# A change to a kernel

A Trainium2 kernel in raw Bass. Each change is traced through the code before it is run; then its result is given, and at the end why.

## The inputs

From the reference program:

~~~python
kernel_name = 'mk_seq_postln_d1_jaxref_r8_a4fd52'
_drawn_inputs = setup_inputs
def setup_inputs(seed: int=0):
    np.random.seed(seed)
    _w = jnp.asarray
    def _L0_attn_setup():
        import jax, jax.numpy as jnp
        import numpy as np
        NUM_HEADS = 16
        EPS = 1e-06
        CHUNK = 128
        key = jax.random.key(seed)
        ks = jax.random.split(key, 6)
        B, T, E = (4, 256, 128)
        s = 0.02
        x = jax.random.normal(ks[0], (B, T, E), jnp.float32)
        Wq = jax.random.normal(ks[1], (E, E), jnp.float32) * s
        Wk = jax.random.normal(ks[2], (E, E), jnp.float32) * s
        Wv = jax.random.normal(ks[3], (E, E), jnp.float32) * s
        Wp = jax.random.normal(ks[4], (E, E), jnp.float32) * s
        bp = jnp.zeros((E,), jnp.float32)
        return {'x': x, 'Wq': Wq, 'Wk': Wk, 'Wv': Wv, 'Wp': Wp, 'bp': bp}
    _L0_attn_in = _L0_attn_setup()
    def _L0_ffn_setup():
        import jax, jax.numpy as jnp
        import numpy as np
        DIM = 128
        def _reference_tuple_inner(x, W_r, W_k, W_v, mu_r, mu_k):
            B, T, C = x.shape
            x_prev = jnp.concatenate([jnp.zeros((B, 1, C), x.dtype), x[:, :-1, :]], axis=1)
            xr = mu_r * x + (1.0 - mu_r) * x_prev
            xk = mu_k * x + (1.0 - mu_k) * x_prev
            r = jax.nn.sigmoid(jnp.einsum('btc,dc->btd', xr, W_r))
            k = jnp.einsum('btc,dc->btd', xk, W_k)
            k_act = jnp.square(jax.nn.relu(k))
            out = r * jnp.einsum('btc,dc->btd', k_act, W_v)
            new_state = x[:, -1, :]
            return (out, new_state)
        key = jax.random.key(seed)
        ks = jax.random.split(key, 6)
        B, T, C = (8, 256, DIM)
        x = jax.random.normal(ks[0], (B, T, C), dtype=jnp.float32)
        s = 1.0 / np.sqrt(C)
        W_r = jax.random.uniform(ks[1], (C, C), jnp.float32, -s, s)
        W_k = jax.random.uniform(ks[2], (C, C), jnp.float32, -s, s)
        W_v = jax.random.uniform(ks[3], (C, C), jnp.float32, -s, s)
        mu_r = jax.random.uniform(ks[4], (C,), jnp.float32)
        mu_k = jax.random.uniform(ks[5], (C,), jnp.float32)
        return {'x': x, 'W_r': W_r, 'W_k': W_k, 'W_v': W_v, 'mu_r': mu_r, 'mu_k': mu_k}
    _L0_ffn_in = _L0_ffn_setup()
    _d = {'L0_attn_x': _L0_attn_in['x'], 'L0_attn_Wq': _L0_attn_in['Wq'], 'L0_attn_Wk': _L0_attn_in['Wk'], 'L0_attn_Wv': _L0_attn_in['Wv'], 'L0_attn_Wp': _L0_attn_in['Wp'], 'L0_attn_bp': _L0_attn_in['bp'], 'L0_ffn_W_r': _L0_ffn_in['W_r'], 'L0_ffn_W_k': _L0_ffn_in['W_k'], 'L0_ffn_W_v': _L0_ffn_in['W_v'], 'L0_ffn_mu_r': _L0_ffn_in['mu_r'], 'L0_ffn_mu_k': _L0_ffn_in['mu_k']}
    _x0 = _d['L0_attn_x']
    _d['L0_attn_x'] = jax.random.normal(jax.random.fold_in(jax.random.key(seed), 1), (16, 512, 128), dtype=_x0.dtype)
    del _x0
    return _d
def setup_inputs(seed=0):
    import zlib
    import numpy as np
    out = dict(_drawn_inputs(seed))
    spreads = {'L0_attn_bp': (0.0, 0.1)}
    factors = {'L0_attn_Wq': 8.0,
     'L0_attn_Wk': 8.0,
     'L0_attn_Wv': 8.0,
     'L0_attn_Wp': 8.0,
     'L0_ffn_W_r': 3.154,
     'L0_ffn_mu_r': 6.231}
    for name, (base, spread) in spreads.items():
        noise = np.random.default_rng([zlib.crc32(name.encode()), seed]).standard_normal(out[name].shape)
        drawn = base * np.exp(spread * noise) if base else spread * noise
        out[name] = jnp.asarray(drawn.astype(out[name].dtype))
    for name, factor in factors.items():
        out[name] = (out[name] * factor).astype(out[name].dtype)
    return out
~~~

## The kernel

This version passes the check below.

~~~python
import concourse.bass as bass
from concourse import mybir
from contextlib import ExitStack
F32 = mybir.dt.float32
ALU = mybir.AluOpType
ACT = mybir.ActivationFunctionType
def postln_block_kernel(nc, x, Wq, Wk, Wv, Wp, bp, W_r, W_k, W_v, mu_r, mu_k, out):
    B, T, E = x.shape
    H, D = 16, 8
    C = 32
    G = J = 4
    TT = T // E
    NB = E // C
    NCH = T // C
    V1 = D + 1
    GV = J * V1
    HV = H * V1
    LAST = 4
    DEN_EPS, LN_EPS = 1e-6, 1e-5
    DMA = 16
    assert E == 128 and H * D == E and T == TT * E and G * J == H
    with ExitStack() as ctx:
        def sb(name, shape):
            return ctx.enter_context(nc.sbuf_tensor(name, shape, F32))
        def ps(name, shape):
            return ctx.enter_context(nc.psum_tensor(name, shape, F32))
        def sem(name):
            return ctx.enter_context(nc.semaphore(name))
        ident = sb("ident", [E, E])
        causal = sb("causal", [E, C])
        head_of_group = sb("head_of_group", [E, J])
        state_mask = sb("state_mask", [E, GV])
        restart = sb("restart", [E, GV, NCH // 2])
        minus_half = sb("minus_half", [E, 2 * TT])
        bias_row = sb("bias_row", [E, E])
        mu = sb("mu", [E, 2])
        one_minus_mu = sb("one_minus_mu", [E, 2])
        w_in = sb("w_in", [E, 7, E])
        wp_in = sb("wp_in", [E, E])
        wT = sb("wT", [E, 7, E])
        WQ, WK, WV, WP, WR, WFK, WFV = range(7)
        MU_R, MU_K = range(2)
        x_sb = sb("x_sb", [E, 2, TT, E])
        xT = sb("xT", [E, T])
        e_z = sb("e_z", [E, 2, T])
        r_z = sb("r_z", [E, 2, T])
        phiT = sb("phiT", [E, 2, 2, T])
        q_by_j = sb("q_by_j", [E, J, T])
        q_bd = sb("q_bd", [E, H, T])
        k_tok = sb("k_tok", [E, TT, E])
        v_bd = sb("v_bd", [E, 2, TT, NB, HV])
        A_sb = sb("A_sb", [E, TT, H, C])
        state = sb("state", [E, 2, GV, NCH // 2])
        state_own = sb("state_own", [E, NCH, GV])
        state_bd = sb("state_bd", [E, G, NCH - 1, GV])
        den = sb("den", [E, 2 * C])
        rden = sb("rden", [E, 2 * C])
        y = sb("y", [E, T])
        yT = sb("yT", [E, T])
        xb = sb("xb", [E, 2, TT, E])
        z1 = sb("z1", [E, TT, E])
        x1 = sb("x1", [E, 2, TT, E])
        x1T = sb("x1T", [E, T + 1])
        mu_x = sb("mu_x", [E, 2, T])
        mixed = sb("mixed", [E, 2, T])
        th = sb("th", [E, TT, E])
        k_relu = sb("k_relu", [E, T])
        k_act = sb("k_act", [E, T])
        rk = sb("rk", [E, TT, E])
        z2 = sb("z2", [E, 2, TT, E])
        stats = sb("stats", [E, 2 * TT, 6])
        moments = sb("moments", [E, 5, 2 * TT])
        var = sb("var", [E, 2 * TT])
        rstd = sb("rstd", [E, 2 * TT])
        shift = sb("shift", [E, 2 * TT])
        o_sb = sb("o_sb", [E, 2, TT, E])
        pA = ps("pA", [E, 2, H, C])
        pZ = ps("pZ", [E, 2, T])
        pW = ps("pW", [E, 4, T])
        def tiles(bank):
            return pW[:, bank, :].rearrange("p (t f) -> p t f", t=TT)
        pXT, pX1T, pKT, pV, pWP, pF = pW[:, 0, :], pW[:, 0, :], tiles(0), tiles(1), tiles(2), tiles(3)
        pK, pR = pW[:, 2, :], tiles(3)
        pK_last, pR_last = pZ[:, 1, :], pZ[:, 0, :].rearrange("p (t f) -> p t f", t=TT)
        pAV = pW[:, 1:3, 0:2 * HV].rearrange("p k (t b n) -> p k t b n", t=2, b=NB)
        def w_ps_view(half):
            return pA[:, half, :, :].rearrange("p h c -> p (h c)").rearrange("p (k f) -> p k f", k=4)
        KVH = GV * NCH // 2
        pKV = pZ[:, :, 0:KVH].rearrange("p k (n t b) -> p k t b n", t=TT // 2, b=NB)
        IDENT_DONE = 2
        HEADS_DONE = 3 + 2 * (E // C)
        CONSTS = 8 + 5 * (E // C)
        Q_POOL, Q_ACT = H // 4, 3 * H // 4
        qkv_loaded, w_loaded, wp_permuted, pool_setup = sem("qkv_loaded"), sem("w_loaded"), sem("wp_permuted"), sem("pool_setup")
        w_ps, w_ready, dve_setup = sem("w_ps"), sem("w_ready"), sem("dve_setup")
        v_bd_zeroed, q_bd_zeroed, state_bd_zeroed = sem("v_bd_zeroed"), sem("q_bd_zeroed"), sem("state_bd_zeroed")
        x_in, out_done, q_bd_in, state_bd_in = sem("x_in"), sem("out_done"), sem("q_bd_in"), sem("state_bd_in")
        xT_ps, z_ps, v_ps, kT_ps, A_ps = sem("xT_ps"), sem("z_ps"), sem("v_ps"), sem("kT_ps"), sem("A_ps")
        av_ps, kv_ps, wp_ps, x1T_ps = sem("av_ps"), sem("kv_ps"), sem("wp_ps"), sem("x1T_ps")
        r_ps, k_ps, f_ps = sem("r_ps"), sem("k_ps"), sem("f_ps")
        xT_ready, z_read, v_ready, q_by_j_act = sem("xT_ready"), sem("z_read"), sem("v_ready"), sem("q_by_j_act")
        k_tok_ready, x1T_ready, th_ready = sem("k_tok_ready"), sem("x1T_ready"), sem("th_ready")
        relu_ready, o_ready = sem("relu_ready"), sem("o_ready")
        phi_ready, A_masked, den_ready = sem("phi_ready"), sem("A_masked"), sem("den_ready")
        q_by_j_dve = sem("q_by_j_dve")
        rden_ready, y_ready, yT_ready, state_ready = sem("rden_ready"), sem("y_ready"), sem("yT_ready"), sem("state_ready")
        mixed_ready, z1_ready = sem("mixed_ready"), sem("z1_ready")
        stats1_ready, stats2_ready = sem("stats1_ready"), sem("stats2_ready")
        moments_ready, var_ready, shift_ready = sem("moments_ready"), sem("var_ready"), sem("shift_ready")
        x1_ready, rk_ready = sem("x1_ready"), sem("rk_ready")
        xb_ready, state_own_ready, k_act_ready = sem("xb_ready"), sem("state_own_ready"), sem("k_act_ready")
        z2_ready, rstd_ready = sem("z2_ready"), sem("rstd_ready")
        last_tiles_ready = sem("last_tiles_ready")
        def wait(eng, s, value):
            if not isinstance(value, int) or value > 0:
                eng.wait_ge(s, value)
        def held(eng, value):
            if not isinstance(value, int):
                eng.compute_val(value)
            return value
        FIRST_LOOPED = LAST + 1
        LOOP_END = B - 1
        DRAINED = B + 1
        assert (LOOP_END - FIRST_LOOPED) % 2 == 0
        def all_steps(eng, step, last_steps):
            for i in range(FIRST_LOOPED):
                step(i, i % 2, lambda lag, i=i: 0 <= i - lag < B)
            with eng.Fori(0, (LOOP_END - FIRST_LOOPED) // 2) as pair:
                for k in range(2):
                    step(pair * 2 + (FIRST_LOOPED + k), (FIRST_LOOPED + k) % 2, lambda lag: True)
            for i in range(LOOP_END, DRAINED):
                step(i, i % 2, lambda lag, i=i: 0 <= i - lag < B)
            last_steps()
        FIRST, SECOND, BOTH = slice(0, TT), slice(TT, 2 * TT), slice(0, 2 * TT)
        LAST_ROUNDS = {(B - 2, 1): B - 2, (B - 3, 2): B - 1, (B - 1, 1): B, (B - 2, 2): B + 1, (B - 1, 2): B + 2}
        def round_of(n, norm):
            return LAST_ROUNDS.get((n, norm), n + norm - 1) if isinstance(n, int) else n + (norm - 1)
        block = ctx.enter_context(nc.Block())
        @block.sync
        def _(sp):
            weights = tuple(enumerate((Wq, Wk, Wv, Wp, W_r, W_k, W_v)))
            sp.dma_start(x_sb[:, 0, :, :], x[0, :, :].rearrange("(t p) f -> p t f", p=E)).then_inc(x_in, DMA)
            for k, w in weights[:3]:
                sp.dma_start(w_in[:, k, :], w[:, :]).then_inc(qkv_loaded, DMA)
            for k, w in weights[3:]:
                sp.dma_start(w_in[:, k, :], w[:, :]).then_inc(w_loaded, DMA)
            sp.dma_start(bias_row[:, :], bp.rearrange("(a f) -> a f", a=1).broadcast_to([E, E])).then_inc(w_loaded, DMA)
            sp.dma_start(mu[:, 0:1], mu_r.rearrange("(f a) -> f a", a=1)).then_inc(w_loaded, DMA)
            sp.dma_start(mu[:, 1:2], mu_k.rearrange("(f a) -> f a", a=1)).then_inc(w_loaded, DMA)
            def store(n, par):
                row, done, stored = held(sp, n), held(sp, n + 1), held(sp, DMA * n)
                held(sp, n * (T * E) * 4)
                wait(sp, out_done, stored)
                sp.wait_ge(o_ready, done)
                sp.dma_start(out[row, :, :].rearrange("(t p) f -> p t f", p=E),
                             o_sb[:, par, :, :]).then_inc(out_done, DMA)
            def step(i, par, live):
                if live(1):
                    n, own = held(sp, i - 1), held(sp, i)
                    if not live(2):
                        sp.wait_ge(state_bd_zeroed, 1)
                    wait(sp, av_ps, n)
                    sp.wait_ge(state_own_ready, own)
                    for g in range(G):
                        sp.dma_start(state_bd[C * g:C * g + C, g, :, :],
                                     state_own[C * g:C * g + C, 0:NCH - 1, :]).then_inc(state_bd_in, DMA)
                if live(4):
                    store(i - 4, par)
                if live(-1):
                    n, used = held(sp, i + 1), held(sp, i)
                    held(sp, (i + 1) * (T * E) * 4)
                    wait(sp, xb_ready, used)
                    wait(sp, xT_ps, n)
                    sp.dma_start(x_sb[:, (par + 1) % 2, :, :],
                                 x[n, :, :].rearrange("(t p) f -> p t f", p=E)).then_inc(x_in, DMA)
                if live(0):
                    used, ready = held(sp, TT * i), held(sp, i + 1)
                    if not live(1):
                        sp.wait_ge(q_bd_zeroed, 3)
                    wait(sp, A_ps, used)
                    sp.wait_ge(q_by_j_act, ready)
                    sp.wait_ge(q_by_j_dve, ready)
                    for g in range(G):
                        sp.dma_start(q_bd[C * g:C * g + C, J * g:J * g + J, :],
                                     q_by_j[C * g:C * g + C, :, :]).then_inc(q_bd_in, DMA)
            def last_steps():
                for n in range(B - 3, B):
                    if n == B - 1:
                        sp.wait_ge(last_tiles_ready, 1)
                    store(n, n % 2)
            all_steps(sp, step, last_steps)
            sp.wait_ge(out_done, DMA * B)
        @block.gpsimd
        def _(pool):
            done = [0]
            def alone(ins):
                done[0] += 1
                ins.then_inc(pool_setup, 1)
                pool.wait_ge(pool_setup, done[0])
            def select(t, rows, compare, fill, base, pattern, step):
                alone(nc.gpsimd.affine_select(out=t[rows, :], in_=t[rows, :], compare_op=compare, fill=fill,
                                              base=base, pattern=pattern, channel_multiplier=step))
            quadrants = [slice(C * q, C * q + C) for q in range(E // C)]
            alone(nc.gpsimd.memset(ident[:, :], 0.0))
            select(ident, slice(0, E), ALU.not_equal, 1.0, 0, [[-1, E]], 1)
            alone(nc.gpsimd.memset(head_of_group[:, :], 1.0))
            for rows in quadrants:
                select(head_of_group, rows, ALU.is_ge, 0.0, 0, [[-D, J]], 1)
                select(head_of_group, rows, ALU.is_ge, 0.0, D - 1, [[D, J]], -1)
            assert done[0] == HEADS_DONE
            nc.gpsimd.memset(q_bd[:, 0:Q_POOL, :], 0.0).then_inc(q_bd_zeroed, 1)
            alone(nc.gpsimd.memset(state_mask[:, :], 1.0))
            for rows in quadrants:
                select(state_mask, rows, ALU.is_ge, 0.0, 0, [[-D, J], [0, V1]], 1)
                select(state_mask, rows, ALU.is_ge, 0.0, D - 1, [[D, J], [0, V1]], -1)
            alone(nc.gpsimd.memset(causal[:, :], 1.0))
            for rows in quadrants:
                select(causal, rows, ALU.is_ge, 0.0, 0, [[1, C]], -1)
            alone(nc.gpsimd.memset(minus_half[:, :], -0.5))
            alone(nc.gpsimd.memset(restart[:, :, :], 1.0))
            alone(nc.gpsimd.memset(restart[:, :, 0:1], 0.0))
            assert done[0] == CONSTS
            def second_residual(n, p):
                pool.wait_ge(rk_ready, n + 1)
                wait(pool, o_ready, n - 1)
                nc.gpsimd.tensor_tensor(z2[:, p, :, :], rk[:, :, :], x1[:, p, :, :], ALU.add).then_inc(z2_ready, 1)
            def inverse_deviation(m, cols, first_used, second_used):
                pool.wait_ge(var_ready, m + 1)
                wait(pool, x1_ready, first_used)
                wait(pool, o_ready, second_used)
                nc.gpsimd.tensor_tensor(rstd[:, cols], var[:, cols], minus_half[:, cols],
                                        ALU.pow).then_inc(rstd_ready, 1)
            def step(i, par, live):
                if live(4):
                    second_residual(i - 4, par)
                if live(3):
                    inverse_deviation(i - 3, BOTH if live(4) else FIRST, i - 3, i - 4)
                if live(1):
                    n = i - 1
                    if not live(2):
                        pool.wait_ge(w_loaded, 7 * DMA)
                    pool.wait_ge(state_ready, 3 * (n + 1))
                    wait(pool, state_bd_in, G * DMA * n)
                    nc.gpsimd.tensor_tensor(state_own[:, :, :].rearrange("p (k c) n -> p k c n", k=2),
                                            state[:, :, :, :].rearrange("p k n c -> p k c n"),
                                            state_mask[:, :].unsqueeze(1).unsqueeze(1).broadcast_to([E, 2, NCH // 2, GV]),
                                            ALU.mult).then_inc(state_own_ready, 1)
                if live(1):
                    n, p = i - 1, (par - 1) % 2
                    pool.wait_ge(xT_ps, n + 1)
                    wait(pool, z1_ready, n - 1)
                    nc.gpsimd.tensor_tensor(xb[:, p, :, :], x_sb[:, p, :, :],
                                            bias_row[:, :].unsqueeze(1).broadcast_to([E, TT, E]),
                                            ALU.add).then_inc(xb_ready, 1)
                if live(3):
                    n = i - 3
                    pool.wait_ge(relu_ready, n + 1)
                    wait(pool, f_ps, n)
                    nc.gpsimd.tensor_tensor(k_act[:, :], k_relu[:, :], k_relu[:, :], ALU.mult).then_inc(k_act_ready, 1)
            def last_steps():
                inverse_deviation(round_of(B - 2, 1), FIRST, B - 2, 0)
                second_residual(B - 3, (B - 3) % 2)
                inverse_deviation(round_of(B - 3, 2), SECOND, 0, B - 3)
                inverse_deviation(round_of(B - 1, 1), FIRST, B - 1, 0)
                inverse_deviation(round_of(B - 2, 2), SECOND, 0, B - 2)
                inverse_deviation(round_of(B - 1, 2), SECOND, 0, B - 1)
            all_steps(pool, step, last_steps)
        @block.scalar
        def _(act):
            def second_norm(n, par, tiles_of_row=range(TT)):
                act.wait_ge(shift_ready, round_of(n, 2) + 1)
                wait(act, out_done, DMA * (n - 1))
                for t in tiles_of_row:
                    last = nc.scalar.activation(o_sb[:, par, t, :], z2[:, par, t, :], ACT.Identity,
                                                bias=shift[:, TT + t:TT + t + 1], scale=rstd[:, TT + t:TT + t + 1])
                last.then_inc(o_ready, 1)
            def mix_input_k(n):
                act.wait_ge(x1T_ps, n + 1)
                wait(act, mixed_ready, 2 * n)
                nc.scalar.activation(x1T[:, 1:T + 1], pX1T, ACT.Copy)
                nc.scalar.activation(mu_x[:, MU_K, :], pX1T, ACT.Copy, scale=mu[:, MU_K:MU_K + 1]).then_inc(x1T_ready, 1)
            def mix_input_r():
                nc.scalar.activation(mu_x[:, MU_R, :], pX1T, ACT.Copy, scale=mu[:, MU_R:MU_R + 1]).then_inc(x1T_ready, 1)
            def relu_k(n, k):
                act.wait_ge(k_ps, n + 1)
                wait(act, k_act_ready, n)
                nc.scalar.activation(k_relu[:, :], k, ACT.Relu).then_inc(relu_ready, 1)
            def tanh_r(n, r):
                act.wait_ge(r_ps, n + 1)
                wait(act, rk_ready, n)
                nc.scalar.activation(th[:, :, :], r, ACT.Tanh, scale=0.5).then_inc(th_ready, 1)
            def step(i, par, live):
                if live(0):
                    n = i
                    act.wait_ge(xT_ps, n + 1)
                    wait(act, v_ps, n)
                    nc.scalar.activation(xT[:, :], pXT, ACT.Copy).then_inc(xT_ready, 1)
                if not live(1) and live(0):
                    act.wait_ge(w_ps, 1)
                    nc.scalar.activation(wT[:, 0:3, :], w_ps_view(0)[:, 0:3, :], ACT.Copy).then_inc(w_ready, 1)
                    nc.scalar.activation(q_bd[:, Q_POOL:Q_ACT, :],
                                         ident[:, 0:1].unsqueeze(2).broadcast_to([E, Q_ACT - Q_POOL, T]),
                                         ACT.Copy, scale=0.0).then_inc(q_bd_zeroed, 1)
                if live(4):
                    second_norm(i - 4, par)
                if live(3):
                    mix_input_k(i - 3)
                    mix_input_r()
                if live(0):
                    n = i
                    act.wait_ge(z_ps, n + 1)
                    wait(act, phi_ready, n)
                    nc.scalar.activation(e_z[:, :, :], pZ[:, :, :], ACT.Exp)
                    nc.scalar.activation(r_z[:, :, :], pZ[:, :, :], ACT.Relu).then_inc(z_read, 1)
                if live(3):
                    relu_k(i - 3, pK)
                if live(0):
                    n = i
                    if not live(1):
                        act.wait_ge(v_bd_zeroed, 1)
                    act.wait_ge(v_ps, n + 1)
                    wait(act, av_ps, n - 1)
                    for b in range(NB):
                        rows = slice(C * b, C * b + C)
                        last = nc.scalar.activation(
                            v_bd[rows, par, :, b, :].rearrange("p t (h e) -> p t h e", e=V1)[:, :, :, 0:D],
                            pV[rows, :, :].rearrange("p t (h e) -> p t h e", e=D), ACT.Copy)
                    last.then_inc(v_ready, 1)
                if live(3):
                    tanh_r(i - 3, pR)
                if not live(1) and live(0):
                    act.wait_ge(w_ps, 2)
                    nc.scalar.activation(wT[:, 3:6, :], w_ps_view(1)[:, 0:3, :], ACT.Copy)
                    nc.scalar.activation(wT[:, 6, :], w_ps_view(1)[:, 3, :], ACT.Copy, scale=0.5).then_inc(w_ready, 1)
                    act.wait_ge(w_loaded, 7 * DMA)
                if live(0):
                    n = i
                    act.wait_ge(kT_ps, n + 1)
                    wait(act, kv_ps, n)
                    nc.scalar.activation(k_tok[:, :, :], pKT, ACT.Copy).then_inc(k_tok_ready, 1)
                if live(0):
                    n = i
                    if not live(1):
                        act.wait_ge(pool_setup, HEADS_DONE)
                    act.wait_ge(phi_ready, n + 1)
                    wait(act, q_bd_in, G * DMA * n)
                    for j in range(J // 2, J):
                        last = nc.scalar.activation(q_by_j[:, j, :], phiT[:, par, 0, :], ACT.Copy,
                                                    scale=head_of_group[:, j:j + 1])
                    last.then_inc(q_by_j_act, 1)
            def last_steps():
                mix_input_k(B - 2)
                mix_input_r()
                relu_k(B - 2, pK_last)
                tanh_r(B - 2, pR_last)
                second_norm(B - 3, (B - 3) % 2)
                mix_input_k(B - 1)
                mix_input_r()
                relu_k(B - 1, pK_last)
                tanh_r(B - 1, pR_last)
                second_norm(B - 2, (B - 2) % 2)
                second_norm(B - 1, (B - 1) % 2, range(TT // 2))
            all_steps(act, step, last_steps)
        @block.vector
        def _(dve):
            nc.vector.memset(v_bd[:, :, :, :, :], 0.0).then_inc(dve_setup, 1)
            nc.vector.memset(x1T[:, 0:1], 0.0)
            dve.wait_ge(dve_setup, 1)
            for b in range(NB):
                for r in range(2):
                    last = nc.vector.memset(v_bd[C * b:C * b + C, r, :, b, :].rearrange(
                        "p t (h e) -> p t h e", e=V1)[:, :, :, D:V1], 1.0)
            last.then_inc(v_bd_zeroed, 1)
            nc.vector.memset(q_bd[:, Q_ACT:H, :], 0.0).then_inc(q_bd_zeroed, 1)
            dve.wait_ge(w_loaded, 7 * DMA)
            nc.vector.tensor_copy(wp_in[:, :].rearrange("p (j g e) -> p j g e", j=J, g=G),
                                  w_in[:, WP, :].rearrange("p (g j e) -> p j g e", g=G, j=J)).then_inc(wp_permuted, 1)
            nc.vector.tensor_scalar(one_minus_mu[:, :], mu[:, :], -1.0, 1.0, ALU.mult, ALU.add).then_inc(dve_setup, 1)
            def stats_of_first(n):
                dve.wait_ge(z1_ready, n + 1)
                for t in range(TT):
                    nc.vector.bn_stats(stats[:, t, :], z1[:, t, :]).then_inc(stats1_ready, 1)
            def stats_of_second(n, p):
                dve.wait_ge(z2_ready, n + 1)
                for t in range(TT):
                    nc.vector.bn_stats(stats[:, TT + t, :], z2[:, p, t, :]).then_inc(stats2_ready, 1)
            def variances(m, cols, stats_ready, stats_value):
                twice_mean, diff, cv, diff2, within = (moments[:, k, cols] for k in range(5))
                dve.wait_ge(stats_ready, stats_value)
                nc.vector.tensor_tensor(diff, stats[:, cols, 1], stats[:, cols, 4],
                                        ALU.subtract).then_inc(moments_ready, 1)
                nc.vector.tensor_tensor(cv, stats[:, cols, 2], stats[:, cols, 5],
                                        ALU.add).then_inc(moments_ready, 1)
                nc.vector.tensor_tensor(twice_mean, stats[:, cols, 1], stats[:, cols, 4],
                                        ALU.add).then_inc(moments_ready, 1)
                dve.wait_ge(moments_ready, 5 * m + 3)
                nc.vector.scalar_tensor_tensor(diff2, diff, 0.25, diff, ALU.mult, ALU.mult).then_inc(moments_ready, 1)
                nc.vector.tensor_scalar(within, cv, 1.0 / E, LN_EPS, ALU.mult, ALU.add).then_inc(moments_ready, 1)
                dve.wait_ge(moments_ready, 5 * (m + 1))
                nc.vector.tensor_tensor(var[:, cols], diff2, within, ALU.add).then_inc(var_ready, 1)
            def shifts(m, cols):
                dve.wait_ge(rstd_ready, m + 1)
                nc.vector.scalar_tensor_tensor(shift[:, cols], moments[:, 0, cols], -0.5, rstd[:, cols],
                                               ALU.mult, ALU.mult).then_inc(shift_ready, 1)
            def first_norm(n, p):
                dve.wait_ge(shift_ready, n + 1 if not isinstance(n, int) else round_of(n, 1) + 1)
                wait(dve, z2_ready, n - 1)
                for t in range(TT):
                    last = nc.vector.tensor_scalar(x1[:, p, t, :], z1[:, t, :], rstd[:, t:t + 1],
                                                   shift[:, t:t + 1], ALU.mult, ALU.add)
                last.then_inc(x1_ready, 1)
            def normalize_attention(n):
                dve.wait_ge(av_ps, n + 1)
                flat = pAV.rearrange("p k t b (g e) -> p k (t b g) e", e=V1)
                halves = lambda a: a[:, :].rearrange("p (k c) -> p k c", k=2)
                nc.vector.tensor_scalar(halves(den), flat[:, :, :, D], DEN_EPS, None, ALU.add).then_inc(den_ready, 1)
                dve.wait_ge(den_ready, n + 1)
                nc.vector.reciprocal(rden[:, :], den[:, :]).then_inc(rden_ready, 1)
                dve.wait_ge(rden_ready, n + 1)
                nc.vector.tensor_tensor(y[:, :].rearrange("p (k a e) -> p k a e", k=2, e=D), flat[:, :, :, 0:D],
                                        halves(rden).unsqueeze(3).broadcast_to([E, 2, C, D]),
                                        ALU.mult).then_inc(y_ready, 1)
                dve.wait_ge(y_ready, n + 1)
                wait(dve, wp_ps, n)
                nc.vector.transpose(yT[:, :], y[:, :]).then_inc(yT_ready, 1)
            def mix(n, m):
                wait(dve, k_ps if m == MU_K else r_ps, n)
                dve.wait_ge(x1T_ready, 2 * n + (1 if m == MU_K else 2))
                nc.vector.scalar_tensor_tensor(mixed[:, m, :], x1T[:, 0:T], one_minus_mu[:, m:m + 1],
                                               mu_x[:, m, :], ALU.mult, ALU.add).then_inc(mixed_ready, 1)
            def mask_scores(n, t):
                dve.wait_ge(A_ps, TT * n + t + 1)
                if t == 0:
                    wait(dve, av_ps, n)
                nc.vector.tensor_tensor(A_sb[:, t, :, :], pA[:, t % 2, :, :],
                                        causal[:, :].unsqueeze(1).broadcast_to([E, H, C]),
                                        ALU.mult).then_inc(A_masked, 1)
            def first_residual(n, p):
                dve.wait_ge(wp_ps, n + 1)
                dve.wait_ge(xb_ready, n + 1)
                nc.vector.tensor_tensor(z1[:, :, :], pWP, xb[:, p, :, :], ALU.add).then_inc(z1_ready, 1)
            def gated(n):
                dve.wait_ge(th_ready, n + 1)
                dve.wait_ge(f_ps, n + 1)
                wait(dve, z2_ready, n)
                nc.vector.scalar_tensor_tensor(rk[:, :, :], th[:, :, :], 1.0, pF, ALU.add,
                                               ALU.mult).then_inc(rk_ready, 1)
            def step(i, par, live):
                if live(4):
                    stats_of_second(i - 4, par)
                    variances(i - 3, BOTH, stats2_ready, TT * (i - 3))
                elif live(3):
                    variances(i - 3, FIRST, stats1_ready, TT * (i - 2))
                if live(1):
                    n = i - 1
                    if not live(2):
                        dve.wait_ge(pool_setup, CONSTS)
                        dve.wait_ge(dve_setup, 2)
                    dve.wait_ge(kv_ps, n + 1)
                    wait(dve, state_own_ready, n)
                    for k in range(2):
                        if k == 1:
                            total = state[:, 0, :, NCH // 2 - 1]
                            chunk_8 = pKV[:, 1, 0, 0, :]
                            dve.wait_ge(state_ready, 3 * n + 1)
                            nc.vector.tensor_tensor(chunk_8, chunk_8, total, ALU.add).then_inc(state_ready, 1)
                            dve.wait_ge(state_ready, 3 * n + 2)
                        nc.vector.tensor_tensor_scan(state[:, k, :, :].rearrange("p n c -> p (n c)"),
                                                     restart[:, :, :].rearrange("p n c -> p (n c)"),
                                                     pZ[:, k, 0:KVH], 0.0, ALU.mult, ALU.add).then_inc(state_ready, 1)
                if live(3):
                    shifts(i - 3, BOTH if live(4) else FIRST)
                    first_norm(i - 3, (par - 3) % 2)
                if not live(0):
                    mask_scores(i - 1, 0)
                    mask_scores(i - 1, 1)
                if live(2):
                    normalize_attention(i - 2)
                if live(0) and live(1):
                    mask_scores(i - 1, 0)
                if live(3):
                    mix(i - 3, MU_K)
                    mix(i - 3, MU_R)
                if live(0) and live(1):
                    mask_scores(i - 1, 1)
                if live(0):
                    n = i
                    dve.wait_ge(z_read, n + 1)
                    wait(dve, av_ps, n - 1)
                    nc.vector.scalar_tensor_tensor(phiT[:, par, :, :], e_z[:, :, :], 1.0, r_z[:, :, :],
                                                   ALU.min, ALU.add).then_inc(phi_ready, 1)
                if live(0):
                    n = i
                    if not live(1):
                        dve.wait_ge(pool_setup, HEADS_DONE)
                    dve.wait_ge(phi_ready, n + 1)
                    wait(dve, q_bd_in, G * DMA * n)
                    for j in range(J // 2):
                        last = nc.vector.tensor_scalar(q_by_j[:, j, :], phiT[:, par, 0, :], head_of_group[:, j:j + 1],
                                                       None, ALU.mult)
                    last.then_inc(q_by_j_dve, 1)
                if not live(1) and live(0):
                    nc.vector.memset(state_bd[:, :, :, :], 0.0).then_inc(state_bd_zeroed, 1)
                if live(1):
                    mask_scores(i - 1, 2)
                    mask_scores(i - 1, 3)
                if live(2):
                    first_residual(i - 2, par)
                if live(2) and not live(0):
                    stats_of_first(i - 2)
                if live(3):
                    gated(i - 3)
                if live(2) and live(0):
                    stats_of_first(i - 2)
            def last_steps():
                def square(n):
                    dve.wait_ge(relu_ready, n + 1)
                    dve.wait_ge(f_ps, n)
                    nc.vector.tensor_tensor(k_act[:, :], k_relu[:, :], k_relu[:, :], ALU.mult).then_inc(k_act_ready, 1)
                def second_residual(n):
                    dve.wait_ge(rk_ready, n + 1)
                    dve.wait_ge(o_ready, n - 1)
                    nc.vector.tensor_tensor(z2[:, n % 2, :, :], rk[:, :, :], x1[:, n % 2, :, :], ALU.add).then_inc(z2_ready, 1)
                def variances_of_first(n):
                    variances(round_of(n, 1), FIRST, stats1_ready, TT * (n + 1))
                def variances_of_second(n):
                    variances(round_of(n, 2), SECOND, stats2_ready, TT * (n + 1))
                variances_of_first(B - 2)
                shifts(round_of(B - 2, 1), FIRST)
                first_norm(B - 2, (B - 2) % 2)
                normalize_attention(B - 1)
                mix(B - 2, MU_K)
                mix(B - 2, MU_R)
                stats_of_second(B - 3, (B - 3) % 2)
                variances_of_second(B - 3)
                first_residual(B - 1, (B - 1) % 2)
                stats_of_first(B - 1)
                variances_of_first(B - 1)
                square(B - 2)
                shifts(round_of(B - 3, 2), SECOND)
                shifts(round_of(B - 1, 1), FIRST)
                first_norm(B - 1, (B - 1) % 2)
                gated(B - 2)
                second_residual(B - 2)
                mix(B - 1, MU_K)
                mix(B - 1, MU_R)
                stats_of_second(B - 2, (B - 2) % 2)
                square(B - 1)
                variances_of_second(B - 2)
                shifts(round_of(B - 2, 2), SECOND)
                gated(B - 1)
                second_residual(B - 1)
                stats_of_second(B - 1, (B - 1) % 2)
                variances_of_second(B - 1)
                shifts(round_of(B - 1, 2), SECOND)
                dve.wait_ge(shift_ready, round_of(B - 1, 2) + 1)
                dve.wait_ge(out_done, DMA * (B - 2))
                for t in range(TT // 2, TT):
                    last = nc.vector.tensor_scalar(o_sb[:, (B - 1) % 2, t, :], z2[:, (B - 1) % 2, t, :],
                                                   rstd[:, TT + t:TT + t + 1], shift[:, TT + t:TT + t + 1],
                                                   ALU.mult, ALU.add)
                last.then_inc(last_tiles_ready, 1)
            all_steps(dve, step, last_steps)
        @block.tensor
        def _(pe):
            mm = nc.tensor.matmul
            def transpose_weights(half, ws):
                for k, w in enumerate(ws):
                    src = wp_in[:, :] if w == WP else w_in[:, w, :]
                    last = nc.tensor.transpose(w_ps_view(half)[:, k, :], src, ident[:, :])
                last.then_inc(w_ps, 1)
            def scores(n, p, t):
                if t == 0:
                    pe.wait_ge(q_bd_in, G * DMA * (n + 1))
                wait(pe, A_masked, TT * n + t - 1)
                for b in range(NB):
                    tok = E * t + C * b
                    last = mm(pA[C * b:C * b + C, t % 2, :, :], phiT[:, p, 1, tok:tok + C],
                              q_bd[:, :, tok:tok + C], start=True, stop=True)
                last.then_inc(A_ps, 1)
            def attend(n, p):
                pe.wait_ge(A_masked, TT * (n + 1))
                wait(pe, z1_ready, n)
                for t in range(TT):
                    for g in range(G):
                        for j in range(J):
                            h = J * g + j
                            mm(pAV[C * j:C * j + C, t // 2, t % 2, :, V1 * g:V1 * g + V1], A_sb[:, t, h, :],
                               v_bd[:, p, t, :, V1 * h:V1 * h + V1], start=(t % 2 == 0 and g == 0), stop=False,
                               skip_group_check=True)
                pe.wait_ge(state_bd_in, G * DMA * (n + 1))
                for ch in range(1, NCH):
                    t, b = ch // NB, ch % NB
                    for j in range(J):
                        last = mm(pAV[C * j:C * j + C, t // 2, t % 2, b, :], phiT[:, p, 0, C * ch:C * ch + C],
                                  state_bd[:, :, ch - 1, V1 * j:V1 * j + V1], start=False,
                                  stop=(t % 2 == 1 and b == NB - 1), skip_group_check=True)
                last.then_inc(av_ps, 1)
            def transpose_x1(n, p):
                pe.wait_ge(x1_ready, n + 1)
                for t in range(TT):
                    last = nc.tensor.transpose(pX1T[:, E * t:E * t + E], x1[:, p, t, :], ident[:, :])
                last.then_inc(x1T_ps, 1)
            def mix_product_k(n, dst):
                pe.wait_ge(mixed_ready, 2 * n + 1)
                mm(dst, wT[:, WFK, :], mixed[:, MU_K, :], start=True, stop=True).then_inc(k_ps, 1)
            def mix_product_r(n, dst):
                pe.wait_ge(mixed_ready, 2 * n + 2)
                for t in range(TT):
                    last = mm(dst[:, t, :], mixed[:, MU_R, E * t:E * t + E], wT[:, WR, :], start=True, stop=True)
                last.then_inc(r_ps, 1)
            def project_attention(n):
                pe.wait_ge(yT_ready, n + 1)
                for t in range(TT):
                    last = mm(pWP[:, t, :], yT[:, E * t:E * t + E], wT[:, WP, :], start=True, stop=True)
                last.then_inc(wp_ps, 1)
            def channel_mix_output(n):
                pe.wait_ge(k_act_ready, n + 1)
                for t in range(TT):
                    last = mm(pF[:, t, :], k_act[:, E * t:E * t + E], wT[:, WFV, :], start=True, stop=True)
                last.then_inc(f_ps, 1)
            def step(i, par, live):
                if live(0):
                    n = i
                    if not live(1):
                        pe.wait_ge(pool_setup, IDENT_DONE)
                    pe.wait_ge(x_in, DMA * (n + 1))
                    wait(pe, k_tok_ready, n)
                    for t in range(TT):
                        last = nc.tensor.transpose(pXT[:, E * t:E * t + E], x_sb[:, par, t, :], ident[:, :])
                    last.then_inc(xT_ps, 1)
                if not live(1) and live(0):
                    pe.wait_ge(qkv_loaded, 3 * DMA)
                    transpose_weights(0, (WQ, WK, WV))
                    pe.wait_ge(w_ready, 1)
                if live(1):
                    n, p = i - 1, (par - 1) % 2
                    pe.wait_ge(v_ready, n + 1)
                    pe.wait_ge(k_tok_ready, n + 1)
                    for t in range(TT):
                        for g in range(G):
                            last = mm(pKV[C * g:C * g + C, t // 2, t % 2, :, :], k_tok[:, t, C * g:C * g + C],
                                      v_bd[:, p, t, :, GV * g:GV * g + GV], start=True, stop=True)
                    last.then_inc(kv_ps, 1)
                if live(2):
                    if live(1):
                        pe.wait_ge(v_ready, i)
                    attend(i - 2, par)
                def first_scores():
                    scores(i - 1, (par - 1) % 2, 0)
                    if not live(2):
                        pe.wait_ge(w_ready, 2)
                    scores(i - 1, (par - 1) % 2, 1)
                if live(2) and live(1):
                    first_scores()
                if live(3):
                    if live(0):
                        pe.wait_ge(xT_ready, i + 1)
                    else:
                        pe.wait_ge(k_tok_ready, B)
                    transpose_x1(i - 3, (par - 3) % 2)
                if live(0):
                    n = i
                    pe.wait_ge(xT_ready, n + 1)
                    wait(pe, state_ready, 3 * n)
                    mm(pZ[:, 0, :], wT[:, WQ, :], xT[:, :], start=True, stop=True)
                    mm(pZ[:, 1, :], wT[:, WK, :], xT[:, :], start=True, stop=True).then_inc(z_ps, 1)
                if not live(2) and live(1):
                    first_scores()
                if live(0):
                    n = i
                    wait(pe, y_ready, n - 1)
                    for t in range(TT):
                        last = mm(pV[:, t, :], xT[:, E * t:E * t + E], wT[:, WV, :], start=True, stop=True)
                    last.then_inc(v_ps, 1)
                if not live(1) and live(0):
                    pe.wait_ge(w_loaded, 7 * DMA)
                    pe.wait_ge(wp_permuted, 1)
                    transpose_weights(1, (WP, WR, WFK, WFV))
                def last_scores():
                    scores(i - 1, (par - 1) % 2, 2)
                    scores(i - 1, (par - 1) % 2, 3)
                if not live(0):
                    last_scores()
                if live(3):
                    pe.wait_ge(y_ready, i - 1)
                    mix_product_k(i - 3, pK)
                    wait(pe, rk_ready, i - 3)
                    mix_product_r(i - 3, pR)
                if live(0) and live(1):
                    last_scores()
                if live(0):
                    n = i
                    pe.wait_ge(phi_ready, n + 1)
                    if live(3):
                        pe.wait_ge(x1T_ready, 2 * (n - 2))
                    for t in range(TT):
                        last = nc.tensor.transpose(pKT[:, t, :], phiT[:, par, 1, E * t:E * t + E], ident[:, :])
                    last.then_inc(kT_ps, 1)
                if live(2):
                    if live(3):
                        pe.wait_ge(relu_ready, i - 2)
                    project_attention(i - 2)
                if live(3):
                    pe.wait_ge(th_ready, i - 2)
                    channel_mix_output(i - 3)
            def last_steps():
                attend(B - 1, (B - 1) % 2)
                pe.wait_ge(x1T_ready, 2 * (B - 2))
                transpose_x1(B - 2, (B - 2) % 2)
                project_attention(B - 1)
                pe.wait_ge(state_ready, 3 * B)
                mix_product_k(B - 2, pK_last)
                mix_product_r(B - 2, pR_last)
                pe.wait_ge(rk_ready, B - 2)
                channel_mix_output(B - 2)
                pe.wait_ge(x1T_ready, 2 * (B - 1))
                transpose_x1(B - 1, (B - 1) % 2)
                pe.wait_ge(relu_ready, B - 1)
                pe.wait_ge(th_ready, B - 1)
                mix_product_k(B - 1, pK_last)
                mix_product_r(B - 1, pR_last)
                pe.wait_ge(rk_ready, B - 1)
                channel_mix_output(B - 1)
            all_steps(pe, step, last_steps)
_INS = ["L0_attn_x", "L0_attn_Wq", "L0_attn_Wk", "L0_attn_Wv", "L0_attn_Wp", "L0_attn_bp",
        "L0_ffn_W_r", "L0_ffn_W_k", "L0_ffn_W_v", "L0_ffn_mu_r", "L0_ffn_mu_k"]
def kernel(**inputs):
    import numpy as _np
    import concourse.bacc as _bacc
    from concourse import mybir as _mybir
    from concourse.bass_utils import run_bass_kernel_spmd as _run
    nc = _bacc.Bacc("TRN2", target_bir_lowering=False, num_devices=1)
    arrays, args = {}, []
    for name in _INS:
        a = _np.ascontiguousarray(inputs[name])
        arrays[f"in_{name}"] = a
        args.append(nc.dram_tensor(f"in_{name}", a.shape, _mybir.dt.from_np(a.dtype), kind="ExternalInput").ap())
    shape = arrays["in_L0_attn_x"].shape
    args.append(nc.dram_tensor("out_0", shape, _mybir.dt.float32, kind="ExternalOutput").ap())
    postln_block_kernel(nc, *args)
    r = _run(nc, [arrays], core_ids=[0])
    return r.results[0]["out_0"]
~~~

## The check

Each version is built for the chip and then run in the instruction-level simulator with its race detector on. The run must end, and the outputs must be finite and agree with the reference within bounds. A version can fail by a data race, a semaphore race, a deadlock, NaN or inf, wrong values, a read of memory that it has not written, or a refusal by the build. The simulator fills memory that was never written with NaN and refuses most reads of bytes that still belong to an earlier tile. The race detector takes semaphore waits and drains, with what follows from them, as order. Queue order serves between TensorE's matmuls and transposes, except in the row-tile case below; on another engine it does not order a compute instruction's write after an earlier compute instruction's read, whatever the distance. It also counts as data races, when nothing orders them, two engines on one PSUM bank and 32-partition quadrant, reads included; two matmuls from different row tiles of one tiling mode into one bank and quadrant; and two Pool instructions in which different Q7 cores both read or both write the same 16 partitions, the cores being counted from each operand's start partition. A wait on an engine's compute instruction covers its earlier compute instructions. Most reads of SBUF or PSUM bytes last written under another tensor's name are refused, padding included.

## Change 1, to the kernel above

~~~diff
--- before.py
+++ after.py
@@ -2,6 +2,7 @@
 from concourse import mybir
 from contextlib import ExitStack
 F32 = mybir.dt.float32
+F32R = mybir.dt.float32r
 ALU = mybir.AluOpType
 ACT = mybir.ActivationFunctionType
 def postln_block_kernel(nc, x, Wq, Wk, Wv, Wp, bp, W_r, W_k, W_v, mu_r, mu_k, out):
@@ -20,8 +21,8 @@
     DMA = 16
     assert E == 128 and H * D == E and T == TT * E and G * J == H
     with ExitStack() as ctx:
-        def sb(name, shape):
-            return ctx.enter_context(nc.sbuf_tensor(name, shape, F32))
+        def sb(name, shape, dtype=F32):
+            return ctx.enter_context(nc.sbuf_tensor(name, shape, dtype))
         def ps(name, shape):
             return ctx.enter_context(nc.psum_tensor(name, shape, F32))
         def sem(name):
@@ -38,10 +39,14 @@
         w_in = sb("w_in", [E, 7, E])
         wp_in = sb("wp_in", [E, E])
         wT = sb("wT", [E, 7, E])
+        w_high = sb("w_high", [E, 2, E], F32R)
+        w_low = sb("w_low", [E, 2, E], F32R)
         WQ, WK, WV, WP, WR, WFK, WFV = range(7)
         MU_R, MU_K = range(2)
         x_sb = sb("x_sb", [E, 2, TT, E])
         xT = sb("xT", [E, T])
+        xT_high = sb("xT_high", [E, T], F32R)
+        xT_low = sb("xT_low", [E, T], F32R)
         e_z = sb("e_z", [E, 2, T])
         r_z = sb("r_z", [E, 2, T])
         phiT = sb("phiT", [E, 2, 2, T])
@@ -95,6 +100,8 @@
         w_ps, w_ready, dve_setup = sem("w_ps"), sem("w_ready"), sem("dve_setup")
         v_bd_zeroed, q_bd_zeroed, state_bd_zeroed = sem("v_bd_zeroed"), sem("q_bd_zeroed"), sem("state_bd_zeroed")
         x_in, out_done, q_bd_in, state_bd_in = sem("x_in"), sem("out_done"), sem("q_bd_in"), sem("state_bd_in")
+        w_high_ready, w_low_ready = sem("w_high_ready"), sem("w_low_ready")
+        xT_high_ready, xT_low_ready = sem("xT_high_ready"), sem("xT_low_ready")
         xT_ps, z_ps, v_ps, kT_ps, A_ps = sem("xT_ps"), sem("z_ps"), sem("v_ps"), sem("kT_ps"), sem("A_ps")
         av_ps, kv_ps, wp_ps, x1T_ps = sem("av_ps"), sem("kv_ps"), sem("wp_ps"), sem("x1T_ps")
         r_ps, k_ps, f_ps = sem("r_ps"), sem("k_ps"), sem("f_ps")
@@ -294,10 +301,12 @@
                     n = i
                     act.wait_ge(xT_ps, n + 1)
                     wait(act, v_ps, n)
+                    nc.scalar.activation(xT_high[:, :], pXT, ACT.Copy).then_inc(xT_high_ready, 1)
                     nc.scalar.activation(xT[:, :], pXT, ACT.Copy).then_inc(xT_ready, 1)
                 if not live(1) and live(0):
                     act.wait_ge(w_ps, 1)
-                    nc.scalar.activation(wT[:, 0:3, :], w_ps_view(0)[:, 0:3, :], ACT.Copy).then_inc(w_ready, 1)
+                    nc.scalar.activation(w_high[:, :, :], w_ps_view(0)[:, 0:2, :], ACT.Copy).then_inc(w_high_ready, 1)
+                    nc.scalar.activation(wT[:, WV, :], w_ps_view(0)[:, WV, :], ACT.Copy).then_inc(w_ready, 1)
                     nc.scalar.activation(q_bd[:, Q_POOL:Q_ACT, :],
                                          ident[:, 0:1].unsqueeze(2).broadcast_to([E, Q_ACT - Q_POOL, T]),
                                          ACT.Copy, scale=0.0).then_inc(q_bd_zeroed, 1)
@@ -365,17 +374,20 @@
         def _(dve):
             nc.vector.memset(v_bd[:, :, :, :, :], 0.0).then_inc(dve_setup, 1)
             nc.vector.memset(x1T[:, 0:1], 0.0)
-            dve.wait_ge(dve_setup, 1)
-            for b in range(NB):
-                for r in range(2):
-                    last = nc.vector.memset(v_bd[C * b:C * b + C, r, :, b, :].rearrange(
-                        "p t (h e) -> p t h e", e=V1)[:, :, :, D:V1], 1.0)
-            last.then_inc(v_bd_zeroed, 1)
-            nc.vector.memset(q_bd[:, Q_ACT:H, :], 0.0).then_inc(q_bd_zeroed, 1)
-            dve.wait_ge(w_loaded, 7 * DMA)
-            nc.vector.tensor_copy(wp_in[:, :].rearrange("p (j g e) -> p j g e", j=J, g=G),
-                                  w_in[:, WP, :].rearrange("p (g j e) -> p j g e", g=G, j=J)).then_inc(wp_permuted, 1)
-            nc.vector.tensor_scalar(one_minus_mu[:, :], mu[:, :], -1.0, 1.0, ALU.mult, ALU.add).then_inc(dve_setup, 1)
+            def rest_of_setup():
+                dve.wait_ge(dve_setup, 1)
+                for b in range(NB):
+                    for r in range(2):
+                        last = nc.vector.memset(v_bd[C * b:C * b + C, r, :, b, :].rearrange(
+                            "p t (h e) -> p t h e", e=V1)[:, :, :, D:V1], 1.0)
+                last.then_inc(v_bd_zeroed, 1)
+                nc.vector.memset(q_bd[:, Q_ACT:H, :], 0.0).then_inc(q_bd_zeroed, 1)
+                dve.wait_ge(w_loaded, 7 * DMA)
+                nc.vector.tensor_copy(wp_in[:, :].rearrange("p (j g e) -> p j g e", j=J, g=G),
+                                      w_in[:, WP, :].rearrange("p (g j e) -> p j g e", g=G, j=J)).then_inc(wp_permuted, 1)
+                nc.vector.tensor_scalar(one_minus_mu[:, :], mu[:, :], -1.0, 1.0, ALU.mult, ALU.add).then_inc(dve_setup, 1)
+            def low_part(dst, full, high):
+                return nc.vector.tensor_tensor(dst, full, high.bitcast(F32), ALU.subtract)
             def stats_of_first(n):
                 dve.wait_ge(z1_ready, n + 1)
                 for t in range(TT):
@@ -446,6 +458,15 @@
                 nc.vector.scalar_tensor_tensor(rk[:, :, :], th[:, :, :], 1.0, pF, ALU.add,
                                                ALU.mult).then_inc(rk_ready, 1)
             def step(i, par, live):
+                if live(0):
+                    n = i
+                    dve.wait_ge(xT_high_ready, n + 1)
+                    wait(dve, z_ps, n)
+                    low_part(xT_low[:, :], pXT, xT_high[:, :]).then_inc(xT_low_ready, 1)
+                if not live(1) and live(0):
+                    dve.wait_ge(w_high_ready, 1)
+                    low_part(w_low[:, :, :], w_ps_view(0)[:, 0:2, :], w_high[:, :, :]).then_inc(w_low_ready, 1)
+                    rest_of_setup()
                 if live(4):
                     stats_of_second(i - 4, par)
                     variances(i - 3, BOTH, stats2_ready, TT * (i - 3))
@@ -633,6 +654,7 @@
                     pe.wait_ge(qkv_loaded, 3 * DMA)
                     transpose_weights(0, (WQ, WK, WV))
                     pe.wait_ge(w_ready, 1)
+                    pe.wait_ge(w_low_ready, 1)
                 if live(1):
                     n, p = i - 1, (par - 1) % 2
                     pe.wait_ge(v_ready, n + 1)
@@ -656,6 +678,7 @@
                 if live(3):
                     if live(0):
                         pe.wait_ge(xT_ready, i + 1)
+                        pe.wait_ge(xT_low_ready, i + 1)
                     else:
                         pe.wait_ge(k_tok_ready, B)
                     transpose_x1(i - 3, (par - 3) % 2)
@@ -663,8 +686,12 @@
                     n = i
                     pe.wait_ge(xT_ready, n + 1)
                     wait(pe, state_ready, 3 * n)
-                    mm(pZ[:, 0, :], wT[:, WQ, :], xT[:, :], start=True, stop=True)
-                    mm(pZ[:, 1, :], wT[:, WK, :], xT[:, :], start=True, stop=True).then_inc(z_ps, 1)
+                    pe.wait_ge(xT_low_ready, n + 1)
+                    for w in (WQ, WK):
+                        mm(pZ[:, w, :], w_high[:, w, :], xT_high[:, :], start=True, stop=False)
+                        mm(pZ[:, w, :], w_low[:, w, :], xT_high[:, :], start=False, stop=False)
+                        last = mm(pZ[:, w, :], w_high[:, w, :], xT_low[:, :], start=False, stop=True)
+                    last.then_inc(z_ps, 1)
                 if not live(2) and live(1):
                     first_scores()
                 if live(0):
~~~

### Trace

1. The diff, hunk by hunk.
- `F32R` is defined; `sb` takes a dtype.
- New SBUF tensors: `w_high`, `w_low` [128, 2, 128] and `xT_high`, `xT_low` [128, 512], all float32r.
- New semaphores: `w_high_ready`, `w_low_ready`, `xT_high_ready`, `xT_low_ready`.
- ScalarE copies `pXT` into `xT_high` before the old copy into `xT`.
- ScalarE copies `w_ps_view(0)[:, 0:2, :]` into `w_high`, and only `WV` into `wT`.
- Most VectorE setup moves into `rest_of_setup`; `low_part` subtracts.
- VectorE's `step` starts with `low_part` from `pXT`; at i = 0 it adds `low_part` from `w_ps_view(0)`, then `rest_of_setup()`.
- TensorE gains waits on `w_low_ready` and `xT_low_ready`.
- `pZ[:, w, :]` is built from three float32r matmuls.

2. Space and banks. The new SBUF is 1 + 1 + 2 + 2 = 6 KiB per partition, small growth. PSUM is unchanged: `pA` is 2 × 16 × 32 × 4 B = 2 banks, `pZ` 2 banks, `pW` 4 banks, 8 in all. `pXT` is `pW[:, 0, :]`, 512 fp32, one whole bank on 128 partitions. `w_ps_view(0)` is `pA[:, 0]`, also one whole bank.

3. Operand legality. Each `low_part` has one PSUM input (`pXT` or `w_ps_view(0)`) and one SBUF input bitcast to fp32, so the limit of one PSUM tensor input for VectorE holds. The outputs are in SBUF. Each matmul has both operands float32r, K = 128, M = 128, N = 512, and fills one bank. Whether the builder accepts a float32r output from ScalarE or VectorE, the Trainium skill does not say; the verdict does not rest on it.

4. Readers of `pXT`, row n = 0. TensorE's four transposes end with `last.then_inc(xT_ps, 1)`, so `xT_ps` = 1. ScalarE passes `act.wait_ge(xT_ps, n + 1)` and issues two instructions:
- S1: `activation(xT_high[:, :], pXT, ACT.Copy).then_inc(xT_high_ready, 1)`
- S2: `activation(xT[:, :], pXT, ACT.Copy).then_inc(xT_ready, 1)`

VectorE runs `dve.wait_ge(xT_high_ready, n + 1)`, then `wait(dve, z_ps, n)`, which for n = 0 emits nothing since the value is not above 0. It then issues V1: `low_part(xT_low[:, :], pXT, xT_high[:, :])`.

5. Is V1 ordered with S2? The wait on `xT_high_ready` covers S1 and what ScalarE ran before it. S2 comes after S1 and is not covered. Before V1 at n = 0, VectorE has issued only the two memsets, with no wait. In the other direction, S2 waits only on `xT_ps` and `v_ps`, and never on `xT_low_ready`. So S2 and V1 are both released by the end of S1, and both read all 512 columns of `pW` bank 0 on all four quadrants. The Trainium skill, "PSUM — Partial Sum Buffer", states that two different engines on one bank and quadrant collide, a ScalarE read against a VectorE read included. The check counts exactly this as a data race. Nothing orders the pair, on any schedule.

6. Later rows. For n = 5, in the loop, V1 waits `xT_high_ready` ≥ 6 and `z_ps` ≥ 5. `z_ps` = 5 comes from the matmuls of row 4, which follow `xT_ready` ≥ 5, that is S2 of row 4, not row 5. For n = 15 the values are 16 and 15, with the same gap. The conflict repeats on all 16 rows.

7. Readers of `w_ps_view(0)` at i = 0. After `act.wait_ge(w_ps, 1)`, ScalarE copies columns 0–255 into `w_high` and increments `w_high_ready`, then reads columns 256–383 into `wT[:, WV, :]` and increments `w_ready`. VectorE waits `dve.wait_ge(w_high_ready, 1)` and reads columns 0–255 of `pA` bank 0. Is that read ordered after the `WV` copy? It has no wait on `w_ready`. Disjoint columns of one bank and quadrant still collide, so this is a second unordered pair. It follows the first in both queues.

8. Overwrites of the banks VectorE now reads. `transpose_x1` writes `pX1T`, bank 0; `pe.wait_ge(xT_low_ready, i + 1)` puts it after V1 of row i. `pKT` (bank 0) is written later in the same step, after `pe.wait_ge(xT_low_ready, n + 1)`. The next `pXT` transposes come later still on TensorE. `pA` bank 0 is next written by `scores(0, p, 0)` at i = 1, after `pe.wait_ge(w_low_ready, 1)`. These close.

9. Reuse of `xT_high` and `xT_low`. S1 of row n overwrites `xT_high` after `wait(act, v_ps, n)`. The `pV` matmuls of row n − 1 follow its `pZ` matmuls on TensorE, so that wait covers them. Those matmuls waited `xT_low_ready` ≥ n, so V1's read of `xT_high` for row n − 1 is covered too. V1 overwrites `xT_low` after `wait(dve, z_ps, n)`, the last reader. TensorE reads `xT_high` after `xT_ready`, which covers S1.

10. Unwritten data. `wT[:, WQ]` and `wT[:, WK]` are no longer written; their only readers were the two removed matmuls. `w_high` is covered by `w_ready` ≥ 1 and `w_low` by `w_low_ready` ≥ 1, both awaited at i = 0 before the `pZ` matmuls. `w_ready` still reaches 2 with the second half.

11. Accumulation. `WQ` = 0 and `WK` = 1 select separate banks of `pZ`. Each group has `start=True` on its first matmul only, and the groups do not interleave. The sum is high·high + low·high + high·low, omitting only low·low, a second-order term.

12. Deadlock from the moved setup? At i = 0 VectorE waits on `xT_high_ready` (needs `xT_ps`, which needs `pool_setup` and `x_in`) and `w_high_ready` (needs `w_ps`, which needs `qkv_loaded`). None depends on VectorE. The consumers of `v_bd_zeroed`, `q_bd_zeroed`, `wp_permuted` and `dve_setup` ≥ 2 all come after these points, and no wait was dropped in the move. In the loop, V1 of row i heads VectorE's step i. It needs TensorE's `pXT` transposes of step i, which head TensorE's step and need `x_in` ≥ 16(i + 1) and `k_tok_ready` ≥ i. The load of row i is issued in SyncE's step i − 1 behind `state_own_ready`, `o_ready` and `xb_ready` values produced in step i − 1 or before, and ScalarE's step i − 1 needs only work of VectorE's step i − 1 or before. No cycle forms.

13. Weighing. No deadlock, unwritten read or wrong sum appears in the printed lines. Two PSUM bank conflicts are unordered on every schedule. The first met is S2 against V1 on `pW` bank 0 at row 0; the `pA` bank 0 pair of step 7 follows. A refusal over float32r at build would come earlier but is not shown by any printed line. The forecast is a data race.

Verdict before the run: it fails with a data race (chance of passing: 3 in 100).

### Result

The version failed with a data race.

~~~text
PsumBankConflict: PSUM bank conflict (core 0): DVE READ(pW) and the earlier Activation READ(pW) both use PSUM bank 4, partitions 0-31, and nothing orders them: the earlier instruction is Activation instruction #2 and engine DVE is only synchronized with Activation instructions through #1.
Prior Instruction I-469 : ACT Activation out=[dt.float32@xT_set:[[512, 128], [1, 512]]] in=[dt.float32@pW_set:[[2048, 128], [1, 512]], 0, 1, 0] func=ActivationFunctionType.Copy  update:S[xT_ready]++1
Current Instruction I-809 : DVE TensorTensor wait:S[xT_high_ready]>=1 out=[dt.float32r@xT_low_set:[[512, 128], [1, 512]]] in=[dt.float32@pW_set:[[2048, 128], [1, 512]], dt.float32@xT_high_set:[[512, 128], [1, 512]]] op=AluOpType.subtract  update:S[xT_low_ready]++1
~~~

## Trying a fix

Step 5 of the trace found this pair: Activation instruction #2 (I-469) is S2, updating xT_ready, and I-809 is V1, synchronized only through #1 by xT_high_ready>=1. Step 7 found its twin on w_ps_view(0). Each VectorE wait must cover ScalarE's last read of the bank.

~~~diff
--- before.py
+++ after.py
@@ -461,9 +461,9 @@
                 if live(0):
                     n = i
-                    dve.wait_ge(xT_high_ready, n + 1)
+                    dve.wait_ge(xT_ready, n + 1)
                     wait(dve, z_ps, n)
                     low_part(xT_low[:, :], pXT, xT_high[:, :]).then_inc(xT_low_ready, 1)
                 if not live(1) and live(0):
-                    dve.wait_ge(w_high_ready, 1)
+                    dve.wait_ge(w_ready, 1)
                     low_part(w_low[:, :, :], w_ps_view(0)[:, 0:2, :], w_high[:, :, :]).then_inc(w_low_ready, 1)
                     rest_of_setup()
~~~

Waiting on xT_ready puts V1 after both ScalarE reads of pXT on every row and still covers the write of xT_high. w_ready >= 1 does the same for w_high and the WV copy. Neither ScalarE copy waits on these VectorE results, so no cycle appears. TensorE's later writes already wait on the low parts. The two older semaphores are merely counted. A hidden fault in the moved setup or in the float32r sums is the remaining risk, and a small one. Chance of passing: 87 in 100.

The patched version passed the check.

The run confirms that both VectorE reads, of `pXT` and of `w_ps_view(0)`, pass behind ScalarE's last reads; the patched version was not run on a chip. The patch cures the fault and keeps the whole change. It gives up only the start of each `low_part` during ScalarE's second copy, the overlap that collided. Nothing waits on `xT_high_ready` or `w_high_ready` any more, so both could be removed. Neither wait was tested alone.

## Why change 1 failed

The rule comes from the check and from the Trainium skill, "PSUM — Partial Sum Buffer": two engines must not be on one bank and quadrant at once, reads included. Before the change, ScalarE alone read `pXT` and the transposed weights in `w_ps_view(0)`, and VectorE's reads of `pA` bank 0 in `mask_scores` came only after TensorE's wait on `w_ready` and its `scores`.

A chip can be harmed: both reads are released by the end of the first copy, and that page reports `PSUM_COLLISION`, status 1004 and mostly wrong read data for such an overlap (not run for this kernel).

The trace in hindsight. Steps 5 and 7 decided it, and both hold: each wait covered ScalarE's first copy only.

The doubt of step 3 is settled for the builder: the kernel was built with float32r outputs. The conflict of step 7 was not reported, since the run stopped earlier; the patched version orders that pair too. Step 6's repeat on all 16 rows was not seen in a failing run. The patch leaves the moved setup of step 12 and the three-matmul sum of step 11 as they were, and the patched version passed with both, so no deadlock or value out of bounds was hidden behind the race.

To carry over. When a change adds a second engine as reader of a PSUM bank, check that every instruction of another engine on that bank and quadrant is ordered before or after the new read. A wait on the one whose result it needs leaves a later one unordered, unless that one waits for the new read; two reads collide, even at disjoint columns.
